# A change to a kernel

A Trainium2 kernel in raw Bass. Each change is traced through the code before it is run; then its result is given, and at the end why.

## The inputs

The reference program's inputs, by name, type and shape:

~~~text
L0_attn_x: float32 [16, 256, 128]
L0_attn_Wq: float32 [128, 128]
L0_attn_Wk: float32 [128, 128]
L0_attn_Wv: float32 [128, 128]
L0_attn_Wo: float32 [128, 128]
L0_ffn_Wr: float32 [8, 128]
L0_ffn_A: float32 [8, 64, 128]
L0_ffn_Bw: float32 [8, 128, 64]
L1_attn_Wq: float32 [128, 128]
L1_attn_Wk: float32 [128, 128]
L1_attn_Wv: float32 [128, 256]
L1_attn_Wg: float32 [128, 256]
L1_attn_Wo: float32 [256, 128]
L1_attn_gn_weight: float32 [64]
L1_ffn_Wqkv: float32 [6, 128, 3072]
L1_ffn_q_scale: float32 [6, 64]
L1_ffn_k_scale: float32 [6, 64]
L1_ffn_Wo: float32 [6, 1024, 128]
L1_ffn_ln_g: float32 [6, 128]
L1_ffn_ln_b: float32 [6, 128]
L1_ffn_W1: float32 [6, 128, 682]
L1_ffn_b1: float32 [6, 682]
L1_ffn_W2: float32 [6, 341, 128]
L1_ffn_b2: float32 [6, 128]
~~~

## The kernel

This version passes the check below. Parts that the changes do not touch are left out, as marked.

~~~python
from contextlib import ExitStack
import numpy as np
import concourse.bass as bass
from concourse import mybir
F32 = mybir.dt.float32
BF16 = mybir.dt.bfloat16
ALU = mybir.AluOpType
ACT = mybir.ActivationFunctionType
AX = mybir.AxisListType.X
P = 128
B, T, D = 16, 256, 128
PAD = 40
TILES = T // P
NEG = -1e30
EPS = 1e-5
# ... lines 16 to 18 left out
PER = CH // T
AH, AD = 16, 8
A_SCALE = 1.0 / float(np.sqrt(np.float32(AD)))
E, R = 8, 64
EC = E * R // P
RH, RK, RV = 4, 32, 64
DEPTH, WH, WD, WIN = 6, 16, 64, 32
INNER = WH * WD
HALF = 8
STEPS = TILES * (WH // HALF)
NPAIR = HALF // 2
NWIN = P // WIN
MLP = 341
MC, MG = 114, 3
COUNTED = """
ln_mean ln_centred ln_squared ln_var ln_logged ln_inverse ln_scaled
# ... lines 35 to 43 stand in the diff
w_ready w_tabled
m_shifted m_xturned m_binned m_merged m_varied m_inverse m_applied m_nturned m_normed m_up m_gelued m_made m_down m_residual
""".split()
def passed(count):
    return count + 1
def scoped(phase):
    def run(nc, sem, *args):
        with ExitStack() as stack:
            phase(nc, sem, lambda name, shape: stack.enter_context(nc.sbuf_tensor(name, shape, F32)), *args)
    return run
def program(nc, h, out):
    def sb(name, shape):
        return nc.alloc_sbuf_tensor(name, shape, F32)
    sems = {}
    def sem(name):
        if name not in sems:
            sems[name] = nc.alloc_semaphore(name)
        return sems[name]
    xT = sb("xT", [P, B + 1, PAD + T])
    ident = sb("ident", [P, P])
    mean_w = sb("mean_w", [P, P])
    norm = sb("norm", [P, B * T])
    logv = sb("logv", [P, B * T])
    eps_col = sb("eps_col", [P, 1])
    banks = nc.alloc_psum_tensor("banks", [P, 8, 512], F32)
    a_w = sb("a_w", [P, 4, P])
    a_hm = sb("a_hm", [P, 4])
    a_mask = sb("a_mask", [P, P])
    e_wr = sb("e_wr", [P, E])
    e_a = sb("e_a", [P, EC, P])
    e_b = sb("e_b", [P, EC, P])
# ... lines 75 to 85 stand in the diff
    w_v = sb("w_v", [P, WH // 2, P])
    w_o = sb("w_o", [P, WH // 2, P])
    w_base = sb("w_base", [P, 2 * TILES, 2 * WD])
    w_scl = sb("w_scl", [P, 2 * WD])
    w_tab = sb("w_tab", [P, 2 * TILES, 2 * WD])
    w_mask = sb("w_mask", [P, TILES, 2, P])
    m_w1 = sb("m_w1", [P, 2 * MG, MC])
    m_w2 = sb("m_w2", [MC, MG, P])
    m_col = sb("m_col", [P, 3 + 2 * MG])
    def load_all(sp):
        loaded = sem("loaded")
        n_loads = [0]
        def load(dst, src):
            sp.dma_start(dst, src).then_inc(loaded, 16)
            n_loads[0] += 1
        for i, b in enumerate(range(0, B, 4)):
            sp.dma_start(xT[:, b:b + 4, PAD:], h["x"][:, b:b + 4, :]).then_inc(sem(f"x_loaded{i}"), 16)
# ... lines 103 to 113 stand in the diff
        @block.sync
        def _(sp):
            for name in COUNTED:
                sp.sem_inc(sem(name), 1)
            sp.sem_inc(sem("m_residual"), NCH)
        @block.vector
        def _(dve):
            nc.vector.memset(mean_w[:], 1.0 / D)
            nc.vector.memset(eps_col[:], EPS)
            nc.vector.memset(xT[:, :, 0:PAD], 0.0)
            nc.vector.memset(xT[:, B, PAD:], 0.0)
    layer_norm(nc, sem, 0, xT, norm, logv, mean_w, eps_col, banks, load_all)
    head_attention(nc, sem, xT, norm, banks, ident, a_w, a_hm, a_mask)
# ... lines 127 to 133 stand in the diff
    layers(nc, sem, h, xT, norm, logv, banks, ident, w_qk, w_v, w_o, w_vo, w_base, w_scl, w_tab,
           w_mask, m_w1, m_w2, m_col, kept, out)
def layer_norm(nc, sem, turn, xT, norm, logv, mean_w, eps_col, banks, loads=None):
    mean_in, centred = sem("ln_mean"), sem("ln_centred")
    squared, var_in, logged = sem("ln_squared"), sem("ln_var"), sem("ln_logged")
    inverse, scaled = sem("ln_inverse"), sem("ln_scaled")
    done = NCH * turn
    def chunk(buf, c):
        return buf[:, c * CH:(c + 1) * CH]
    def of(buf):
        return buf.rearrange("p (b t) -> p b t", b=PER)
    def stream(c):
        return xT[:, c * PER:(c + 1) * PER, PAD:PAD + T]
    with nc.Block() as block:
# ... lines 148 to 152 left out
        def _(pe):
            def variance(c):
                pe.wait_ge(squared, passed(done + c + 1))
                nc.tensor.matmul(banks[:, c, :], mean_w[:], chunk(logv, c), start=True, stop=True).then_inc(var_in, 1)
# ... lines 157 to 165 left out
        def _(dve):
            def scale(c):
                dve.wait_ge(inverse, passed(done + c + 1))
                dve.wait_ge(centred, passed(done + c + 1))
                nc.vector.tensor_tensor(chunk(norm, c), chunk(norm, c), chunk(logv, c), ALU.mult).then_inc(scaled, 1)
# ... lines 171 to 179 left out
        def _(pool):
            for c in range(NCH):
                pool.wait_ge(centred, passed(done + c + 1))
                nc.gpsimd.tensor_tensor(chunk(logv, c), chunk(norm, c), chunk(norm, c), ALU.mult).then_inc(squared, 1)
        @block.scalar
        def _(act):
            nc.scalar.preload_act_table_set("natural_log_exp_and_others")
            for c in range(NCH):
                act.wait_ge(var_in, passed(done + c + 1))
                nc.scalar.activation(chunk(logv, c), banks[:, c, :], ACT.Ln, bias=eps_col[:]).then_inc(logged, 1)
                act.wait_ge(logged, passed(done + c + 1))
                nc.scalar.activation(chunk(logv, c), chunk(logv, c), ACT.Exp, scale=-0.5).then_inc(inverse, 1)
@scoped
def head_attention(nc, sem, sb, xT, norm, banks, ident, w, head_mask, mask):
    ROUNDS, LAG = 4, 3
    WIDE = 40
    xa = [sb(f"a_x{i}", [P, T]) for i in range(2)]
# ... lines 197 to 206 left out
    oT = sb("a_oT", [P, T])
    S = {n: sem("a_" + n) for n in (
        "cleared xcopy proj qmasked vproj vtaken scored masked copied maxed centred0 centred1 exped turned "
        "taken valued logged inverse odone wo_done added").split()}
# ... lines 211 to 227 left out
    with nc.Block() as block:
        @block.gpsimd
        def _(pool):
            for i in range(2):
                nc.gpsimd.memset(v[i][:], 0.0).then_inc(S["cleared"], 1)
            def copy(b, k):
                pool.wait_ge(S["vproj"], passed(b - 1))
                pool.sem_inc(sem("gate"), 1)
                nc.gpsimd.tensor_copy(xa[k][:], norm[:, bass.ds(b * T, T)]).then_inc(S["xcopy"], 1)
            for b in range(2):
                nc.gpsimd.tensor_copy(xa[b][:], norm[:, b * T:(b + 1) * T]).then_inc(S["xcopy"], 1)
# ... lines 239 to 253 left out
        def _(pe):
            def project(b, k):
                bank = 7 - k
                pe.wait_ge(S["xcopy"], passed(b + 1))
# ... lines 258 to 262 left out
                pe.sem_inc(sem("gate"), 1)
# ... lines 264 to 267 left out
            def iteration(j, k, b, n, live, more):
# ... lines 269 to 280 left out
                if live(0):
# ... lines 282 to 285 left out
                    pe.sem_inc(sem("gate"), 1)
                    for t in range(TILES):
                        for s in range(4):
                            rows = slice(32 * s, 32 * s + 32)
# ... lines 290 to 295 left out
                    pe.sem_inc(sem("gate"), 1)
                    if live(3):
                        pe.wait_ge(S["taken"], passed(n(3) * 3))
                        pe.sem_inc(sem("gate"), 1)
                    turn(0)
                    turn(1)
                if live(3):
# ... lines 303 to 307 left out
                        pe.sem_inc(sem("gate"), 1)
                        nc.tensor.matmul(banks[:, 6 + k3, :], zeros[:, 0:64].bitcast(BF16), zeros[:].bitcast(BF16),
                                         start=True, stop=False)
                    pe.sem_inc(sem("gate"), 1)
                    for t in range(TILES):
                        for add_up in range(2):
                            for s in range(4):
                                cols = slice(32 * j3, 32 * j3 + 32)
# ... lines 316 to 324 left out
                    pe.sem_inc(sem("gate"), 1)
# ... lines 326 to 330 left out
                    pe.sem_inc(sem("gate"), 1)
# ... lines 332 to 338 left out
        def _(dve):
# ... lines 340 to 343 left out
            def add(b, k):
                dve.wait_ge(S["wo_done"], passed(b + 1))
                rows = xT[:, bass.ds(b, 1), PAD:PAD + T].rearrange("p b t -> p (b t)")
                nc.vector.tensor_tensor(rows, rows, banks[:, 6 + k, 0:T], ALU.add).then_inc(S["added"], 1)
# ... lines 348 to 380 left out
        def _(act):
            nc.scalar.preload_act_table_set("natural_log_exp_and_others")
            def take_queries_keys(b, k):
                act.wait_ge(S["proj"], passed(b + 1))
                nc.scalar.activation(kT[k][:], banks[:, 7 - k, T:2 * T], ACT.Copy)
                for r in range(ROUNDS):
                    last = nc.scalar.activation(qm[k][:, r, :], banks[:, 7 - k, 0:T], ACT.Copy,
                                                scale=head_mask[:, r:r + 1])
                last.then_inc(S["qmasked"], 1)
            def take_values(b, k):
                act.wait_ge(S["vproj"], passed(b + 1))
                nc.scalar.activation(
                    v[k][:].rearrange("p t s (j x) -> p (t s) j x", x=WIDE)[:, :, :, 0:AD],
                    banks[:, 7 - k, 0:TILES * P].rearrange("p (s j d) -> p s j d", j=ROUNDS, d=AD), ACT.Copy)\
                    .then_inc(S["vtaken"], 1)
            def invert(b, k):
                act.wait_ge(S["valued"], passed(b * ROUNDS))
                nc.scalar.activation(rtotal[:], banks[:, 6 + k, T:2 * T], ACT.Ln).then_inc(S["logged"], 1)
                act.wait_ge(S["logged"], passed(b))
                nc.scalar.activation(rtotal[:], rtotal[:], ACT.Exp, scale=-1.0).then_inc(S["inverse"], 1)
            def iteration(j, k, b, n, live, more):
                j1, j2 = (j - 1) % ROUNDS, (j - 2) % ROUNDS
                def take(part):
                    act.wait_ge(S["turned"], passed(n(2) * 3 - 2 + part))
                    nc.scalar.activation(prT[j2 % 2][:].rearrange("p s a q -> p (s a q)")[:, part * 512:(part + 1) * 512],
                                         banks[:, 4 + part % 2, :], ACT.Copy).then_inc(S["taken"], 1)
# ... lines 407 to 430 left out
            act.wait_ge(S["cleared"], passed(5))
# ... lines 432 to 435 left out
def experts(nc, sem, sb, xT, norm, banks, ident, wr, ea, eb, spread, before):
# ... lines 437 to 449 left out
    gated, mixed, made, applied, added = (sem("e_gated"), sem("e_mixed"), sem("e_made"), sem("e_applied"),
                                          sem("e_added"))
    steps = [0]
    with nc.Block() as block:
        @block.tensor
        def _(pe):
# ... lines 456 to 458 left out
            nc.tensor.transpose(banks[0:E, 5, 0:B], gates[:], ident[0:B, 0:B]).then_inc(on_pe, 1)
# ... lines 460 to 464 left out
            with pe.Fori(0, B // 2) as i:
                for k in range(2):
                    b = i * 2 + k
                    pe.wait_ge(gated, passed(b + 1))
# ... lines 469 to 473 left out
                for k in range(2):
                    b = i * 2 + k
                    pe.wait_ge(made, passed(b + 1))
                    pe.wait_ge(added, passed(i * 2))
# ... lines 478 to 480 left out
        def _(dve):
# ... lines 482 to 493 left out
            link(nc.vector.tensor_reduce(rank[:], ahead[:], AX, ALU.add))
# ... lines 495 to 497 left out
            link(nc.vector.tensor_tensor(ex[:], ex[:], rank[:], ALU.mult))
            link(nc.vector.tensor_reduce(tot[:], ex[:], AX, ALU.add))
            link(nc.vector.reciprocal(tot[:], tot[:]))
            nc.vector.tensor_scalar(gates[:], ex[:], tot[:], None, ALU.mult).then_inc(on_act, 1)
# ... lines 502 to 505 left out
            with dve.Fori(0, B // 2) as i:
                for k in range(2):
                    b = i * 2 + k
                    dve.wait_ge(mixed, passed(i * 2))
                    nc.vector.tensor_tensor(bg[k][:], eb[:], gcol[:, :, bass.ds(b, 1)].broadcast_to([P, EC, P]),
                                            ALU.mult).then_inc(gated, 1)
                for k in range(2):
# ... lines 513 to 515 left out
                    nc.vector.tensor_tensor(wb[k][:], banks[:, k, 0:P], ident[:], ALU.add).then_inc(made, 1)
                for k in range(2):
                    b = i * 2 + k
                    dve.wait_ge(applied, passed(b + 1))
                    rows = xT[:, bass.ds(b, 1), PAD:PAD + T].rearrange("p b t -> p (b t)")
                    nc.vector.tensor_tensor(rows, rows, banks[:, 2 + k, 0:T], ALU.add).then_inc(added, 1)
        @block.scalar
        def _(act):
# ... lines 524 to 549 stand in the diff
        with eng.Fori(1, B // 2) as half:
            for k in range(2):
# ... lines 552 to 707 stand in the diff
           kept, out):
    N = B * STEPS
    LAG = 4
    xs = [sb(f"w_xs{t}", [P, P]) for t in range(TILES)]
    sq = sb("w_sq", [P, 2, HALF, WD])
    t1 = [sb(f"w_t1{i}", [P, 2 * HALF * WD]) for i in range(2)]
    t2 = [sb(f"w_t2{i}", [P, 2 * HALF * WD]) for i in range(2)]
    ss = [sb(f"w_ss{i}", [P, 2 * HALF]) for i in range(2)]
# ... lines 716 to 728 left out
    def slot(buf, i, rows=P):
        return buf[0:rows, i * CH:(i + 1) * CH]
# ... lines 731 to 734 left out
    bins = sb("m_bins", [P, PER * TILES, 6])
    moments = sb("m_moments", [P, PER * TILES, 2])
    spread = sb("m_spread", [P, PER * TILES])
    inverse = sb("m_inverse_std", [P, PER * TILES])
    power = sb("m_power", [P, PER * TILES])
    nm = [slot(spare1, MG + 3 + k) for k in range(2)]
    S = {n: sem("w_" + n) for n in (
        "weights mlp_weights shifted0 shifted1 fused fused_taken0 fused_taken1 qk q_squared k_squared k_rotated q_rotated sums "
        "guarded logged rnorm added normed turned q_turned k_turned u_made u_taken edged scored masked maxed centred "
        "exped totalled total_logged inverse weighted p_turned p_taken valued y_taken y_turned residual ready tabled").split()}
    stored, summed = sem("stored"), sem("summed")
# ... lines 746 to 754 left out
        def one(j, seq, live, last=False):
# ... lines 756 to 779 left out
    with nc.Block() as block:
        @block.sync
        def _(sp):
            for layer in range(DEPTH):
                sp.wait_ge(M["residual"], finished(layer, 0))
                sp.sem_inc(sem("gate"), 1)
                sp.wait_ge(S["u_made"], passed(layer * N * 2 + N))
                sp.sem_inc(sem("gate"), 1)
                for dst, name in ((w1, "m_w1"), (w2, "m_w2"), (col, "m_col")):
                    sp.dma_start(dst[:], h[name][bass.ds(layer, 1)].squeeze(0)).then_inc(S["mlp_weights"], 16)
                sp.wait_ge(S["u_made"], passed((layer + 1) * N * 2))
                sp.sem_inc(sem("gate"), 1)
                sp.wait_ge(S["tabled"], passed(layer + 1))
                sp.sem_inc(sem("gate"), 1)
                sp.wait_ge(M["residual"], finished(layer, 2))
                sp.sem_inc(sem("gate"), 1)
                if layer + 1 < DEPTH:
                    load_window_weights(sp, S["weights"], h, layer + 1, wqk, wv, wo, scl)
            for c in range(NCH):
                sp.wait_ge(summed, c + 1)
# ... lines 800 to 802 left out
        def _(pool):
            nc.gpsimd.memset(kT[:, :, 0:WIN], 0.0).then_inc(S["ready"], 1)
            nc.gpsimd.memset(floor[:, 0:1], -1e-24).then_inc(S["ready"], 1)
            nc.gpsimd.memset(floor[:, 1:2], 65536.0 * 1e-24).then_inc(S["ready"], 1)
            nc.gpsimd.memset(power[:], -0.5).then_inc(S["ready"], 1)
            pool.wait_ge(S["ready"], passed(4))
            pool.sem_inc(sem("gate"), 1)
            def one_layer(layer):
                def shift_chunk(c, k):
                    pool.wait_ge(S["residual"], passed(layer * B * TILES + 2 * TILES * (c + 1)))
                    pool.wait_ge(M["xturned"], passed(layer * NCH + c - 1))
                    pool.sem_inc(sem("gate"), 1)
                    made = (layer * (NCH - 2) + c - 2) * 2
                    for rows, back in ((slice(0, 64), 0), (slice(64, P), 1)):
# ... lines 817 to 820 left out
                        pool.sem_inc(sem("gate"), 1)
                def invert(c):
                    pool.wait_ge(M["varied"], passed(layer * NCH + c + 1))
                    pool.sem_inc(sem("gate"), 1)
                    nc.gpsimd.tensor_tensor(inverse[:], spread[:], power[:], ALU.pow).then_inc(M["inverse"], 1)
                def iteration(j, seq, n, live, final):
                    j2 = (j - 2) % STEPS
                    def add(i, name):
# ... lines 829 to 831 left out
                        nc.gpsimd.tensor_tensor(v1, v1, v2[:, :, ::-1, :], ALU.add).then_inc(S["added"], 1)
# ... lines 833 to 838 left out
                        pool.sem_inc(sem("gate"), 1)
# ... lines 840 to 865 left out
        def _(pe):
            def fuse(turn, part):
                for par in range(2):
                    if part == 1:
                        pe.wait_ge(S["fused_taken0"], passed(turn * 2 + par + 1))
                        pe.sem_inc(sem("gate"), 1)
                    rows = slice(64 * par, 64 * par + 64)
# ... lines 873 to 880 left out
                pe.sem_inc(sem("gate"), 1)
# ... lines 882 to 887 left out
                pe.sem_inc(sem("gate"), 1)
# ... lines 889 to 896 left out
            def one_layer(layer):
# ... lines 898 to 906 left out
                    pe.sem_inc(sem("gate"), 1)
# ... lines 908 to 917 left out
                    pe.sem_inc(sem("gate"), 1)
# ... lines 919 to 924 left out
                    pe.sem_inc(sem("gate"), 1)
# ... lines 926 to 935 left out
                    pe.sem_inc(sem("gate"), 1)
# ... lines 937 to 944 left out
                        pe.sem_inc(sem("gate"), 1)
# ... lines 946 to 949 left out
                def iteration(j, seq, n, live, final):
# ... lines 951 to 959 left out
                        pe.sem_inc(sem("gate"), 1)
# ... lines 961 to 967 left out
                        pe.sem_inc(sem("gate"), 1)
# ... lines 969 to 981 left out
                        pe.sem_inc(sem("gate"), 1)
# ... lines 983 to 996 left out
                        pe.sem_inc(sem("gate"), 1)
# ... lines 998 to 1014 left out
                    def scores():
# ... lines 1016 to 1019 left out
                        pe.sem_inc(sem("gate"), 1)
                        tk, hk = j1 // 2, j1 % 2
                        for par in range(2):
                            rows = slice(64 * par, 64 * par + 64)
                            bank = banks[:, 5 + par, 0:2 * P].rearrange("p (a g r) -> p g a r", a=2, r=WIN)
# ... lines 1025 to 1037 left out
                        pe.sem_inc(sem("gate"), 1)
# ... lines 1039 to 1051 left out
                        pe.sem_inc(sem("gate"), 1)
# ... lines 1053 to 1057 left out
                        pe.sem_inc(sem("gate"), 1)
# ... lines 1059 to 1114 left out
        def _(dve):
# ... lines 1116 to 1134 left out
            def one_layer(layer):
# ... lines 1136 to 1145 left out
                    dve.sem_inc(sem("gate"), 1)
# ... lines 1147 to 1162 left out
                def add_chunk(c, k):
                    dve.wait_ge(M["down"], passed(done + c + 1))
                    rows = xT[:, bass.ds(c * PER, PER), PAD:PAD + T]
# ... lines 1166 to 1170 left out
                        dve.sem_inc(sem("gate"), 1)
                        result = kept[:, bass.ds(c * PER, PER), :]
                        nc.vector.tensor_tensor(result, result, rows, ALU.add).then_inc(summed, 1)
                def iteration(j, seq, n, live, final):
# ... lines 1175 to 1207 left out
                    def add_tile():
                        dve.wait_ge(S["y_turned"], passed(tiles(layer, j, seq, 4)))
                        lo = PAD + (j // 2) * P
                        rows = xT[:, bass.ds(seq - 1, 1), lo:lo + P].rearrange("p b t -> p (b t)")
# ... lines 1212 to 1263 left out
        def _(act):
# ... lines 1265 to 1407 left out
            act.wait_ge(S["ready"], passed(3))
# ... lines 1409 to 1414 left out
def enter_layers(nc, sem, xT, norm, logv, mean_w, eps_col, banks, kept, wv, wo, wvo, base, scl, tab):
    mean_in, centred = sem("ln_mean"), sem("ln_centred")
    squared, var_in, logged = sem("ln_squared"), sem("ln_var"), sem("ln_logged")
    inverse, scaled = sem("ln_inverse"), sem("ln_scaled")
    moved, weights, tabled = sem("moved"), sem("w_weights"), sem("w_tabled")
    fused, taken0, taken1 = sem("w_fused"), sem("w_fused_taken0"), sem("w_fused_taken1")
# ... lines 1421 to 1431 left out
    with nc.Block() as block:
        @block.tensor
        def _(pe):
            def variance(c):
                pe.wait_ge(squared, passed(done + c + 1))
                nc.tensor.matmul(banks[:, c, :], mean_w[:], chunk(logv, c), start=True, stop=True).then_inc(var_in, 1)
# ... lines 1438 to 1444 left out
            pe.wait_ge(logged, passed(done + 4))
            for part in range(2):
                for par in range(2):
                    rows = slice(64 * par, 64 * par + 64)
# ... lines 1449 to 1453 left out
        def _(dve):
            def scale(c):
                dve.wait_ge(inverse, passed(done + c + 1))
                dve.wait_ge(centred, passed(done + c + 1))
                dve.wait_ge(moved, c + 1)
                nc.vector.tensor_tensor(stream(c), of(chunk(norm, c)), of(chunk(logv, c)), ALU.mult).then_inc(scaled, 1)
            dve.wait_ge(weights, 64)
            nc.vector.tensor_tensor(tab[:], base[:], scl[:].unsqueeze(1).broadcast_to([P, 2 * TILES, 2 * WD]),
                                    ALU.mult).then_inc(tabled, 1)
# ... lines 1463 to 1471 left out
            for par in range(2):
                dve.wait_ge(fused, passed(2 + par + 1))
                nc.vector.tensor_copy(fused_weights(1, par), fused_bank(1, par)).then_inc(taken1, 1)
        @block.gpsimd
        def _(pool):
            for c in range(NCH):
                pool.wait_ge(centred, passed(done + c + 1))
                nc.gpsimd.tensor_tensor(chunk(logv, c), chunk(norm, c), chunk(norm, c), ALU.mult).then_inc(squared, 1)
        @block.scalar
        def _(act):
            nc.scalar.preload_act_table_set("natural_log_exp_and_others")
            for c in range(NCH):
                act.wait_ge(var_in, passed(done + c + 1))
                nc.scalar.activation(chunk(logv, c), banks[:, c, :], ACT.Ln, bias=eps_col[:]).then_inc(logged, 1)
                act.wait_ge(logged, passed(done + c + 1))
                nc.scalar.activation(chunk(logv, c), chunk(logv, c), ACT.Exp, scale=-0.5).then_inc(inverse, 1)
            for par in range(2):
                act.wait_ge(fused, passed(par + 1))
                nc.scalar.activation(fused_weights(0, par), fused_bank(0, par), ACT.Copy).then_inc(taken0, 1)
def load_window_weights(sp, weights, h, layer, wqk, wv, wo, scl):
    def of(name):
        return h[name][bass.ds(layer, 1)] if not isinstance(layer, int) else h[name][layer:layer + 1]
    sp.dma_start(wqk[:], of("w_qk").squeeze(0)).then_inc(weights, 16)
    sp.dma_start(wv[:], of("w_v").squeeze(0)).then_inc(weights, 16)
    sp.dma_start(wo[:], of("w_o").squeeze(0)).then_inc(weights, 16)
    sp.dma_start(scl[:], of("w_scl").broadcast_to([P, 2 * WD])).then_inc(weights, 16)
def arranged(x, **w):
    f = np.float32
    h = {k: np.asarray(v) for k, v in w.items()}
    t = {}
    t["x"] = np.asarray(x).transpose(2, 0, 1)
    t["ident"] = np.eye(P, dtype=f)
    t["a_w"] = np.stack([h["L0_attn_" + n].T for n in ("Wq", "Wk", "Wv", "Wo")], 1)
    p = np.arange(P)
    t["a_hm"] = (p[:, None] // AD % 4 == np.arange(4)).astype(f)
    t["a_mask"] = np.where(p[None] <= p[:, None], 0, NEG).astype(f)
    t["e_wr"] = h["L0_ffn_Wr"].T
    t["e_a"] = h["L0_ffn_A"].reshape(EC, P, D).transpose(1, 0, 2)
    t["e_b"] = h["L0_ffn_Bw"].transpose(0, 2, 1).reshape(EC, P, D).transpose(1, 0, 2)
    t["e_spread"] = (np.arange(E * R)[None] // R == np.arange(E)[:, None]).astype(f)
    t["e_before"] = (np.arange(E)[None] < np.arange(E)[:, None]).astype(f)
    def swapped(m):
        return m.reshape(D, RH, 2, RK // 2)[:, :, ::-1].reshape(D, RH * RK)
# ... lines 1515 to 1527 stand in the diff
    half = np.arange(0, WD, 2, dtype=f)
    freq = (f(1) / f(10000) ** (half / f(WD))).astype(f)
    pos = np.arange(T, dtype=f)
    ang = (pos[:, None] * freq[None]).astype(f)
    power = ((pos - T // 2) / f(WIN // 2)).astype(f)
    scale = ((half + f(0.4 * WD)) / f(1.4 * WD)).astype(f)[None] ** power[:, None]
    cos, sin = np.cos(ang), np.sin(ang)
    tab = np.stack([np.stack([np.concatenate([cos * m, cos * m], 1) for m in (scale * f(8 * 256), 256 / scale)], 1),
                    np.stack([np.concatenate([sin * m, -sin * m], 1) for m in (scale * f(8 * 256), 256 / scale)], 1)], 1)
    t["w_base"] = tab.reshape(TILES, P, 2, 2 * WD).transpose(1, 0, 2, 3).reshape(P, 2 * TILES, 2 * WD).astype(f)
    i, j = (p % WIN)[:, None], np.arange(2 * WIN)[None]
    seen = (j >= i) & (j <= i + WIN)
    first = seen & ((j >= WIN) | (p[:, None] >= WIN))
    m = np.where(np.stack([first] + [seen] * (TILES - 1), 1), 0, NEG).reshape(P, TILES, 2, 1, WIN)
    t["w_mask"] = np.broadcast_to(m, (P, TILES, 2, NPAIR, WIN)).reshape(P, TILES, 2, P).astype(f)
# ... lines 1543 to 1546 left out
    t["w_scl"] = np.concatenate([h["L1_ffn_q_scale"], h["L1_ffn_k_scale"]], 1)
    def groups(m):
        m = m.reshape(*m.shape[:-1], 2, MLP)
        m = np.concatenate([m, np.zeros((*m.shape[:-1], MG * MC - MLP), m.dtype)], -1)
        return np.moveaxis(m.reshape(*m.shape[:-1], MG, MC), -2, -3).reshape(*m.shape[:-2], 2 * MG, MC)
    t["m_w1"] = groups(h["L1_ffn_W1"])
    w2 = h["L1_ffn_W2"]
    w2 = np.concatenate([w2, np.zeros((DEPTH, MG * MC - MLP, D), w2.dtype)], 1)
    t["m_w2"] = w2.reshape(DEPTH, MG, MC, D).transpose(0, 2, 1, 3)
    b1 = groups(h["L1_ffn_b1"])
    b1 = np.concatenate([b1, np.zeros((DEPTH, 2 * MG, P - MC), b1.dtype)], 2).transpose(0, 2, 1)
# ... lines 1558 to 1570 left out
~~~

## The check

Each version is built for the chip and then run in the instruction-level simulator with its race detector on. The run must end, and the outputs must be finite and agree with the reference within bounds. A version can fail by a data race, a semaphore race, a deadlock, NaN or inf, wrong values, a read of memory that it has not written, or a refusal by the build. The simulator fills memory that was never written with NaN and refuses most reads of bytes that still belong to an earlier tile. The race detector takes semaphore waits and drains, with what follows from them, as order. Queue order serves between TensorE's matmuls and transposes, except in the row-tile case below; on another engine it does not order a compute instruction's write after an earlier compute instruction's read, whatever the distance. It also counts as data races, when nothing orders them, two engines on one PSUM bank and 32-partition quadrant, reads included; two matmuls from different row tiles of one tiling mode into one bank and quadrant; and two Pool instructions in which different Q7 cores both read or both write the same 16 partitions, the cores being counted from each operand's start partition. A wait on an engine's compute instruction covers its earlier compute instructions. Most reads of SBUF or PSUM bytes last written under another tensor's name are refused, padding included.

## Change 1, to the kernel above

~~~diff
--- before.py
+++ after.py
@@ -35,9 +35,8 @@
 a_cleared a_xcopy a_proj a_qmasked a_vproj a_vtaken a_scored a_masked a_copied a_maxed a_centred0
 a_centred1 a_exped a_turned a_taken a_valued a_logged a_inverse a_odone a_wo_done a_added
 e_gated e_mixed e_made e_applied e_added
-r_xcopy r_qk r_vg r_qktaken r_rotated r_vgtaken r_scored r_decayed r_summed r_squared r_sums r_ssum r_inv
-r_weighted r_scaled r_kmasked
-r_gated r_turned r_took r_wo r_added r_ready
+r_xcopy r_qk0 r_qk1 r_v r_g r_taken0 r_taken1 r_rotated r_vtaken r_gtaken r_scored r_decayed r_summed r_squared
+r_ssq r_logged r_inv r_evicted r_ratio r_gated r_wo r_added r_cleared
 w_shifted0 w_shifted1 w_fused w_fused_taken0 w_fused_taken1 w_qk w_q_squared w_k_squared w_k_rotated w_q_rotated w_sums w_guarded
 w_logged w_rnorm w_added w_normed w_turned w_q_turned w_k_turned w_u_made w_u_taken w_edged w_scored w_masked w_maxed
 w_centred w_exped w_totalled w_total_logged w_inverse w_weighted w_p_turned w_p_taken w_valued w_y_taken w_y_turned w_residual
@@ -75,11 +74,10 @@
     e_spread = sb("e_spread", [E, EC * P])
     e_before = sb("e_before", [B, E, E])
     r_w = sb("r_w", [P, 4, P])
-    r_hm = sb("r_hm", [P, RH])
     r_wv = sb("r_wv", [P, RH * RV])
     r_wg = sb("r_wg", [P, RH * RV])
     r_wo = sb("r_wo", [P, 2, P])
-    r_gn = sb("r_gn", [P, RV])
+    r_gn = sb("r_gn", [P, 1])
     r_tab = sb("r_tab", [P, 2, 2, T])
     r_decay = sb("r_decay", [P, RH, T])
     w_qk = sb("w_qk", [P, 2 * INNER])
@@ -103,11 +101,10 @@
         for dst, name in ((ident, "ident"), (a_w, "a_w"), (a_hm, "a_hm"), (a_mask, "a_mask"),
                           (e_wr, "e_wr"), (e_a, "e_a"), (e_b, "e_b"), (e_spread, "e_spread"),
                           (r_w, "r_w"), (r_wv, "r_wv"), (r_wg, "r_wg"), (r_wo, "r_wo"),
-                          (r_tab, "r_tab"), (r_hm, "r_hm"), (r_decay, "r_decay"), (w_base, "w_base"),
+                          (r_tab, "r_tab"), (r_gn, "r_gn"), (r_decay, "r_decay"), (w_base, "w_base"),
                           (w_mask, "w_mask")):
             load(dst[:], h[name])
         load(e_before[:], h["e_before"].partition_broadcast(B))
-        load(r_gn[:], h["r_gn"].partition_broadcast(P))
         load_window_weights(sp, sem("w_weights"), h, 0, w_qk, w_v, w_o, w_scl)
         sp.wait_ge(loaded, 16 * n_loads[0])
     with nc.Block() as block:
@@ -127,7 +124,7 @@
     layer_norm(nc, sem, 1, xT, norm, logv, mean_w, eps_col, banks)
     experts(nc, sem, xT, norm, banks, ident, e_wr, e_a, e_b, e_spread, e_before)
     layer_norm(nc, sem, 2, xT, norm, logv, mean_w, eps_col, banks)
-    retention(nc, sem, xT, norm, logv, banks, ident, eps_col, r_w, r_wv, r_wg, r_wo, r_gn, r_tab, r_decay, r_hm)
+    retention(nc, sem, xT, norm, banks, eps_col, r_w, r_wv, r_wg, r_wo, r_gn, r_tab, r_decay)
     kept = sb("kept", [P, B, T])
     w_vo = sb("w_vo", [P, WH, P])
     enter_layers(nc, sem, xT, norm, logv, mean_w, eps_col, banks, kept, w_v, w_o, w_vo, w_base, w_scl, w_tab)
@@ -524,26 +521,24 @@
             act.wait_ge(chain, 9)
             nc.scalar.activation(ex[:], ex[:], ACT.Exp).then_inc(on_act, 1)
 @scoped
-def retention(nc, sem, sb, xT, norm, spare, banks, ident, eps_col, w, wv, wg, wo, gn, tab, decay, head_mask):
+def retention(nc, sem, sb, xT, norm, banks, eps_col, w, wv, wg, wo, gn, tab, decay):
     xa = sb("r_x", [P, T])
     rot = sb("r_rot", [P, 2, T])
     rot2 = sb("r_rot2", [P, 2, T])
-    km = sb("r_km", [P, RH, T])
     v = [sb(f"r_v{i}", [P, TILES, RH * RV]) for i in range(2)]
-    g = [sb(f"r_g{i}", [P, TILES, RH * RV]) for i in range(2)]
-    att = sb("r_att", [P, RH, 3, P])
-    osb = [sb(f"r_o{i}", [P, TILES * RH, RV]) for i in range(2)]
-    osq = sb("r_osq", [P, TILES * RH, RV])
-    ss = sb("r_ss", [P, TILES * RH])
-    rs = sb("r_rs", [P, TILES * RH])
-    power = sb("r_power", [P, TILES * RH])
+    g = [sb(f"r_g{i}", [P, 2, T]) for i in range(2)]
+    att = sb("r_att", [P, RH, 3 * P])
+    o = [sb(f"r_o{i}", [P, 2, T]) for i in range(2)]
+    squares = sb("r_squares", [P, 2 * T])
+    logs = sb("r_logs", [P, 2 * T])
+    inverse = sb("r_inverse", [P, 2, T])
+    ratio = sb("r_ratio_buf", [P, 2, T])
     oT = sb("r_oT", [P, 2, T])
-    xcopy, qk, vg, qktaken, rotated = sem("r_xcopy"), sem("r_qk"), sem("r_vg"), sem("r_qktaken"), sem("r_rotated")
-    vgtaken, scored, decayed, summed = sem("r_vgtaken"), sem("r_scored"), sem("r_decayed"), sem("r_summed")
-    squared, sums, ssum, inv = sem("r_squared"), sem("r_sums"), sem("r_ssum"), sem("r_inv")
-    weighted, scaled = sem("r_weighted"), sem("r_scaled")
-    gated, turned, took, wo_done, added = sem("r_gated"), sem("r_turned"), sem("r_took"), sem("r_wo"), sem("r_added")
-    ready, kmasked = sem("r_ready"), sem("r_kmasked")
+    head_mean = sb("r_head_mean", [P, P])
+    S = {n: sem("r_" + n) for n in (
+        "xcopy qk0 qk1 v g taken0 taken1 rotated vtaken gtaken scored decayed summed squared ssq logged inv evicted ratio "
+        "gated wo added cleared").split()}
+    QA, QB, VB, GB, SC = 0, 1, 2, 3, 4
     def pipeline(eng, iteration):
         for i in range(2):
             iteration(i, i, lambda lag: lag <= i)
@@ -552,156 +547,175 @@
                 iteration(half * 2 + k, k, lambda lag: True)
         for i in range(B, B + 2):
             iteration(i, i % 2, lambda lag: lag > i - B)
+    def flat(bank):
+        return banks[:, bank, :].rearrange("p (a t) -> p a t", a=2)
     with nc.Block() as block:
         @block.gpsimd
         def _(pool):
-            nc.gpsimd.memset(power[:], -0.5).then_inc(ready, 1)
-            pool.wait_ge(ready, passed(1))
             def iteration(i, k, live):
                 if live(0):
-                    pool.wait_ge(vg, passed(i))
+                    pool.wait_ge(S["g"], passed(i))
                     pool.sem_inc(sem("gate"), 1)
-                    nc.gpsimd.tensor_copy(xa[:], norm[:, bass.ds(i * T, T)]).then_inc(xcopy, 1)
-                    pool.wait_ge(rotated, passed(i + 1))
-                    pool.wait_ge(scored, passed(i))
-                    nc.gpsimd.tensor_tensor(km[:], rot[:, 1, :].unsqueeze(1).broadcast_to([P, RH, T]),
-                                            head_mask[:].unsqueeze(2).broadcast_to([P, RH, T]), ALU.mult)\
-                        .then_inc(kmasked, 1)
-                if live(1):
-                    pool.wait_ge(ssum, passed(i))
-                    nc.gpsimd.tensor_tensor(rs[:], ss[:], power[:], ALU.pow).then_inc(inv, 1)
+                    nc.gpsimd.tensor_copy(xa[:], norm[:, bass.ds(i * T, T)]).then_inc(S["xcopy"], 1)
+                    pool.wait_ge(S["taken0"], passed(i + 1))
+                    pool.wait_ge(S["taken1"], passed(i + 1))
+                    nc.gpsimd.tensor_tensor(rot[:], rot[:], rot2[:], ALU.add).then_inc(S["rotated"], 1)
+                if live(2):
+                    pool.wait_ge(S["inv"], passed(i - 1))
+                    pool.wait_ge(S["gtaken"], passed(i - 1))
+                    pool.wait_ge(S["gated"], passed(i - 2))
+                    nc.gpsimd.tensor_tensor(ratio[:], g[k][:], inverse[:], ALU.mult).then_inc(S["ratio"], 1)
             pipeline(pool, iteration)
         @block.tensor
         def _(pe):
             def iteration(i, k, live):
                 if live(0):
-                    pe.wait_ge(xcopy, passed(i + 1))
-                    pe.wait_ge(qktaken, passed(i * 2))
+                    pe.wait_ge(S["xcopy"], passed(i + 1))
+                    if live(1):
+                        pe.wait_ge(S["taken1"], passed(i))
                     if live(2):
-                        pe.wait_ge(took, passed(i - 2))
-                    for j in range(4):
-                        last = nc.tensor.matmul(banks[:, j % 2, (j // 2) * T:(j // 2 + 1) * T], w[:, j, :], xa[:],
+                        pe.wait_ge(S["evicted"], passed(i - 1))
+                        pe.wait_ge(S["squared"], passed(i - 1))
+                    pe.sem_inc(sem("gate"), 1)
+                    for bank in range(2):
+                        for j in range(2):
+                            last = nc.tensor.matmul(banks[:, QA + bank, j * T:(j + 1) * T], w[:, 2 * j + bank, :], xa[:],
+                                                    start=True, stop=True)
+                        last.then_inc(S[f"qk{bank}"], 1)
+                    if live(2):
+                        pe.wait_ge(S["logged"], passed(i - 1))
+                    elif live(1):
+                        pe.wait_ge(S["vtaken"], passed(i))
+                    pe.sem_inc(sem("gate"), 1)
+                    for t in range(TILES):
+                        last = nc.tensor.matmul(banks[:, VB, t * RH * RV:(t + 1) * RH * RV], xa[:, t * P:(t + 1) * P],
+                                                wv[:], start=True, stop=True)
+                    last.then_inc(S["v"], 1)
+                    if live(2):
+                        pe.wait_ge(S["added"], passed(i - 2))
+                    elif live(1):
+                        pe.wait_ge(S["gtaken"], passed(i))
+                    pe.sem_inc(sem("gate"), 1)
+                    for c in range(2):
+                        last = nc.tensor.matmul(banks[:, GB, c * T:(c + 1) * T], wg[:, c * P:(c + 1) * P], xa[:],
                                                 start=True, stop=True)
-                    last.then_inc(qk, 1)
-                    pe.wait_ge(vgtaken, passed(i * 2))
-                    if live(2):
-                        pe.wait_ge(added, passed(i - 2))
+                    last.then_inc(S["g"], 1)
+                if live(1):
+                    pe.wait_ge(S["decayed"], passed(i * 2))
+                    pe.wait_ge(S["vtaken"], passed(i))
+                    if live(0):
+                        pe.wait_ge(S["taken0"], passed(i + 1))
+                    else:
+                        pe.wait_ge(S["evicted"], passed(i - 1))
+                        pe.wait_ge(S["squared"], passed(i - 1))
+                    pe.sem_inc(sem("gate"), 1)
+                    for c in range(2):
+                        for t in range(TILES):
+                            for s in range(2):
+                                hd = 2 * c + s
+                                last = nc.tensor.matmul(
+                                    banks[64 * s:64 * s + 64, QA, c * T + t * P:(c + 1) * T],
+                                    v[1 - k][:, t, hd * RV:(hd + 1) * RV], att[:, hd, 2 * t * P:(2 + t) * P],
+                                    start=(t == 0), stop=(t == 1))
+                    last.then_inc(S["summed"], 1)
+                if live(0):
+                    pe.wait_ge(S["rotated"], passed(i + 1))
+                    if live(1):
+                        pe.wait_ge(S["decayed"], passed(i * 2))
+                    pe.sem_inc(sem("gate"), 1)
                     for t in range(TILES):
-                        cols = slice(t * RH * RV, (t + 1) * RH * RV)
-                        nc.tensor.matmul(banks[:, 2, cols], xa[:, t * P:(t + 1) * P], wv[:], start=True, stop=True)
-                        last = nc.tensor.matmul(banks[:, 3, cols], xa[:, t * P:(t + 1) * P], wg[:],
-                                                start=True, stop=True)
-                    last.then_inc(vg, 1)
+                        for hd in range(RH):
+                            rows = slice(RK * hd, RK * hd + RK)
+                            last = nc.tensor.matmul(banks[:, SC + hd, 2 * t * P:(2 + t) * P],
+                                                    rot[rows, 1, t * P:(t + 1) * P], rot[rows, 0, t * P:T],
+                                                    start=True, stop=True)
+                    last.then_inc(S["scored"], 1)
                 if live(1):
-                    pe.wait_ge(vgtaken, passed(i * 2))
-                    pe.wait_ge(decayed, passed(i * 2))
-                    pe.wait_ge(weighted, passed(i - 1))
-                    u = v[1 - k]
-                    for hd in range(RH):
-                        cols = slice(hd * RV, (hd + 1) * RV)
-                        nc.tensor.matmul(banks[:, 7, hd * RV:(hd + 1) * RV], att[:, hd, 0, :], u[:, 0, cols],
-                                         start=True, stop=True)
-                        for c in range(2):
-                            last = nc.tensor.matmul(banks[:, 7, (RH + hd) * RV:(RH + hd + 1) * RV],
-                                                    att[:, hd, 1 + c, :], u[:, c, cols], start=(c == 0), stop=(c == 1))
-                    last.then_inc(summed, 1)
+                    pe.wait_ge(S["squared"], passed(i))
+                    if live(0):
+                        pe.wait_ge(S["vtaken"], passed(i + 1))
+                    else:
+                        pe.wait_ge(S["logged"], passed(i - 1))
+                    pe.sem_inc(sem("gate"), 1)
+                    nc.tensor.matmul(banks[:, VB, :], head_mean[:], squares[:], start=True, stop=True)\
+                        .then_inc(S["ssq"], 1)
                 if live(2):
-                    pe.wait_ge(gated, passed(i - 1))
+                    pe.wait_ge(S["gated"], passed(i - 1))
                     if live(0):
-                        pe.wait_ge(qktaken, passed(i * 2 + 2))
+                        pe.wait_ge(S["gtaken"], passed(i + 1))
                     else:
-                        pe.wait_ge(took, passed(i - 2))
-                    for t in range(TILES):
-                        for c in range(2):
-                            last = nc.tensor.transpose(
-                                banks[:, 0, (c * 2 + t) * P:(c * 2 + t + 1) * P],
-                                osb[k][:, t * RH:(t + 1) * RH, :].rearrange("p h d -> p (h d)")[:, c * P:(c + 1) * P],
-                                ident[:])
-                    last.then_inc(turned, 1)
-                if live(0):
-                    pe.wait_ge(rotated, passed(i + 1))
-                    pe.wait_ge(kmasked, passed(i + 1))
-                    pe.wait_ge(decayed, passed(i * 2))
-                    for hd in range(RH):
-                        nc.tensor.matmul(banks[:, 4 + hd // 2, (hd % 2) * T:(hd % 2 + 1) * T], km[:, hd, 0:P],
-                                         rot[:, 0, :], start=True, stop=True)
-                        last = nc.tensor.matmul(banks[:, 6, hd * P:(hd + 1) * P], km[:, hd, P:2 * P],
-                                                rot[:, 0, P:2 * P], start=True, stop=True)
-                    last.then_inc(scored, 1)
-                if live(2):
-                    pe.wait_ge(took, passed(i - 1))
-                    if live(0):
-                        pe.wait_ge(vgtaken, passed(i * 2 + 2))
-                    else:
-                        pe.wait_ge(added, passed(i - 2))
+                        pe.wait_ge(S["added"], passed(i - 2))
+                    pe.sem_inc(sem("gate"), 1)
                     for c in range(2):
-                        last = nc.tensor.matmul(banks[:, 3, 0:T], wo[:, c, :], oT[:, c, :], start=(c == 0), stop=(c == 1))
-                    last.then_inc(wo_done, 1)
+                        last = nc.tensor.matmul(banks[:, GB, 0:T], wo[:, c, :], oT[:, c, :], start=(c == 0), stop=(c == 1))
+                    last.then_inc(S["wo"], 1)
+            pe.wait_ge(S["cleared"], passed(4))
             pipeline(pe, iteration)
         @block.vector
         def _(dve):
+            for s in range(2):
+                for u in range(2):
+                    nc.vector.memset(head_mean[64 * s:64 * s + 64, 64 * u:64 * u + 64], 1.0 / RV if s == u else 0.0)\
+                        .then_inc(S["cleared"], 1)
             def iteration(i, k, live):
                 if live(0):
-                    dve.wait_ge(qk, passed(i + 1))
-                    dve.wait_ge(scored, passed(i))
-                    dve.wait_ge(rotated, passed(i))
-                    nc.vector.tensor_tensor(rot[:].rearrange("p a t -> p (a t)"), banks[:, 0, :],
-                                            tab[:, 0, :, :].rearrange("p a t -> p (a t)"), ALU.mult).then_inc(qktaken, 1)
-                    nc.vector.tensor_tensor(rot2[:].rearrange("p a t -> p (a t)"), banks[:, 1, :],
-                                            tab[:, 1, :, :].rearrange("p a t -> p (a t)"), ALU.mult).then_inc(qktaken, 1)
-                    dve.wait_ge(qktaken, passed(i * 2 + 2))
-                    nc.vector.tensor_tensor(rot[:], rot[:], rot2[:], ALU.add).then_inc(rotated, 1)
-                o = osb[1 - k]
+                    dve.wait_ge(S["qk0"], passed(i + 1))
+                    if live(1):
+                        dve.wait_ge(S["scored"], passed(i))
+                    nc.vector.tensor_tensor(rot[:], flat(QA), tab[:, 0, :, :], ALU.mult).then_inc(S["taken0"], 1)
+                    dve.wait_ge(S["qk1"], passed(i + 1))
+                    if live(1):
+                        dve.wait_ge(S["rotated"], passed(i))
+                    nc.vector.tensor_tensor(rot2[:], flat(QB), tab[:, 1, :, :], ALU.mult).then_inc(S["taken1"], 1)
+                if live(2):
+                    dve.wait_ge(S["ratio"], passed(i - 1))
+                    dve.wait_ge(S["evicted"], passed(i - 1))
+                    dve.wait_ge(S["wo"], passed(i - 2))
+                    nc.vector.tensor_tensor(oT[:], o[k][:], ratio[:], ALU.mult).then_inc(S["gated"], 1)
                 if live(1):
-                    dve.wait_ge(squared, passed(i))
-                    dve.wait_ge(inv, passed(i - 1))
-                    nc.vector.tensor_reduce(ss[:], osq[:], AX, ALU.add).then_inc(sums, 1)
-                    dve.wait_ge(sums, passed(i))
-                    nc.vector.tensor_scalar(ss[:], ss[:], 1.0 / RV, EPS, ALU.mult, ALU.add).then_inc(ssum, 1)
-                    if live(2):
-                        dve.wait_ge(turned, passed(i - 2))
-                    nc.vector.tensor_tensor(o[:], banks[:, 7, :].rearrange("p (h d) -> p h d", d=RV),
-                                            gn[:].unsqueeze(1).broadcast_to([P, TILES * RH, RV]), ALU.mult)\
-                        .then_inc(weighted, 1)
+                    dve.wait_ge(S["summed"], passed(i))
+                    nc.vector.tensor_scalar(o[1 - k][:], flat(QA), gn[:], None, ALU.mult).then_inc(S["evicted"], 1)
                 if live(0):
-                    dve.wait_ge(scored, passed(i + 1))
-                    nc.vector.tensor_tensor(att[:, :, 0:2, :].rearrange("p h a q -> p h (a q)"),
-                                            banks[:, 4:6, :].rearrange("p b (h q) -> p (b h) q", q=T),
-                                            decay[:], ALU.mult).then_inc(decayed, 1)
-                    nc.vector.tensor_tensor(att[:, :, 2, :], banks[:, 6, :].rearrange("p (h q) -> p h q", q=P),
-                                            decay[:, :, 0:P], ALU.mult).then_inc(decayed, 1)
-                if live(1):
-                    dve.wait_ge(inv, passed(i))
-                    dve.wait_ge(weighted, passed(i))
-                    nc.vector.tensor_tensor(o[:], o[:], rs[:].unsqueeze(2).broadcast_to([P, TILES * RH, RV]),
-                                            ALU.mult).then_inc(scaled, 1)
-                    dve.wait_ge(scaled, passed(i))
-                    nc.vector.tensor_tensor(o[:].rearrange("p h d -> p (h d)"), o[:].rearrange("p h d -> p (h d)"),
-                                            g[1 - k][:].rearrange("p t n -> p (t n)"), ALU.mult).then_inc(gated, 1)
+                    dve.wait_ge(S["scored"], passed(i + 1))
+                    if live(1):
+                        dve.wait_ge(S["summed"], passed(i))
+                    nc.vector.tensor_tensor(att[:, :, 0:T], banks[:, SC:SC + RH, 0:T], decay[:], ALU.mult)\
+                        .then_inc(S["decayed"], 1)
+                    nc.vector.tensor_tensor(att[:, :, T:3 * P], banks[:, SC:SC + RH, T:3 * P], decay[:, :, 0:P], ALU.mult)\
+                        .then_inc(S["decayed"], 1)
                 if live(2):
-                    dve.wait_ge(wo_done, passed(i - 1))
+                    dve.wait_ge(S["wo"], passed(i - 1))
                     rows = xT[:, bass.ds(i - 2, 1), PAD:PAD + T].rearrange("p b t -> p (b t)")
-                    nc.vector.tensor_tensor(rows, rows, banks[:, 3, 0:T], ALU.add).then_inc(added, 1)
+                    nc.vector.tensor_tensor(rows, rows, banks[:, GB, 0:T], ALU.add).then_inc(S["added"], 1)
             pipeline(dve, iteration)
         @block.scalar
         def _(act):
             def iteration(i, k, live):
+                if live(2):
+                    act.wait_ge(S["ssq"], passed(i - 1))
+                    nc.scalar.activation(logs[:], banks[:, VB, :], ACT.Ln, bias=eps_col[:]).then_inc(S["logged"], 1)
+                    act.wait_ge(S["logged"], passed(i - 1))
+                    act.wait_ge(S["ratio"], passed(i - 2))
+                    nc.scalar.activation(inverse[:].rearrange("p a t -> p (a t)"), logs[:], ACT.Exp, scale=-0.5)\
+                        .then_inc(S["inv"], 1)
                 if live(0):
-                    act.wait_ge(vg, passed(i + 1))
+                    nc.scalar.preload_act_table(ACT.Silu)
+                    act.wait_ge(S["v"], passed(i + 1))
                     if live(2):
-                        act.wait_ge(gated, passed(i - 1))
-                    nc.scalar.activation(g[k][:].rearrange("p t n -> p (t n)"), banks[:, 3, :], ACT.Silu)\
-                        .then_inc(vgtaken, 1)
-                    nc.scalar.activation(v[k][:].rearrange("p t n -> p (t n)"), banks[:, 2, :], ACT.Copy)\
-                        .then_inc(vgtaken, 1)
+                        act.wait_ge(S["summed"], passed(i - 1))
+                    nc.scalar.activation(v[k][:].rearrange("p t n -> p (t n)"), banks[:, VB, :], ACT.Copy)\
+                        .then_inc(S["vtaken"], 1)
                 if live(1):
-                    act.wait_ge(summed, passed(i))
-                    act.wait_ge(ssum, passed(i - 1))
-                    nc.scalar.activation(osq[:].rearrange("p h d -> p (h d)"), banks[:, 7, :], ACT.Square)\
-                        .then_inc(squared, 1)
-                if live(2):
-                    act.wait_ge(turned, passed(i - 1))
-                    nc.scalar.activation(oT[:].rearrange("p c t -> p (c t)"), banks[:, 0, :], ACT.Copy).then_inc(took, 1)
+                    act.wait_ge(S["summed"], passed(i))
+                    if live(2):
+                        act.wait_ge(S["ssq"], passed(i - 1))
+                    nc.scalar.activation(squares[:], banks[:, QA, :], ACT.Square).then_inc(S["squared"], 1)
+                if live(0):
+                    act.wait_ge(S["g"], passed(i + 1))
+                    if live(2):
+                        act.wait_ge(S["ratio"], passed(i - 1))
+                    nc.scalar.activation(g[k][:], flat(GB), ACT.Silu).then_inc(S["gtaken"], 1)
+                    nc.scalar.preload_act_table_set("natural_log_exp_and_others")
             pipeline(act, iteration)
 @scoped
 def layers(nc, sem, sb, h, xT, spare0, spare1, banks, ident, wqk, wv, wo, wvo, base, scl, tab, mask, w1, w2, col,
@@ -1515,13 +1529,12 @@
     t["r_w"] = np.stack([h["L1_attn_Wq"], swapped(h["L1_attn_Wq"]), h["L1_attn_Wk"], swapped(h["L1_attn_Wk"])], 1)
     t["r_wv"], t["r_wg"] = h["L1_attn_Wv"], h["L1_attn_Wg"]
     t["r_wo"] = h["L1_attn_Wo"].reshape(2, P, D).transpose(1, 0, 2)
-    t["r_gn"] = h["L1_attn_gn_weight"]
+    t["r_gn"] = np.tile(h["L1_attn_gn_weight"], 2)[:, None]
     freq = (f(1) / f(10000) ** (np.arange(0, RK, 2, dtype=f) / f(RK))).astype(f)
     ang = (np.arange(T, dtype=f)[None] * freq[:, None]).astype(f)
     cos, sin = np.tile(np.cos(ang), (2 * RH, 1)), np.tile(np.concatenate([-np.sin(ang), np.sin(ang)]), (RH, 1))
     both = np.stack([cos, sin], 1)
     t["r_tab"] = np.stack([both * f(RK ** -0.5), both], 2).astype(f)
-    t["r_hm"] = (p[:, None] // RK == np.arange(RH)).astype(f)
     gamma = 1 - 2.0 ** (-5.0 - np.arange(RH))
     rel = np.arange(T)[None] - p[:, None]
     t["r_decay"] = np.where(rel[:, None] >= 0, gamma[None, :, None] ** np.maximum(rel, 0)[:, None], 0).astype(f)
~~~

### Trace

1. Hunks in the diff's order.
   - `COUNTED`: the old `r_*` names are replaced by 23 new ones.
   - Setup: `r_hm` is dropped and `r_gn` becomes `[P, 1]`.
   - `load_all`: `r_gn` is loaded plainly in place of `r_hm`, and its broadcast load goes.
   - Call site: `retention` no longer takes `logv`, `ident` or the head mask.
   - Buffers: `km`, `osb`, `osq`, `ss`, `rs` and `power` go. `o`, `squares`, `logs`, `inverse`, `ratio` and `head_mean` come. Banks are named QA=0, QB=1, VB=2, GB=3, SC=4 to 7.
   - All four compute engines' bodies are rewritten.
   - `arranged`: `r_gn` is tiled twice and `r_hm` is removed.

2. Names and loads. The 23 names in `S` all appear in `COUNTED`: xcopy, qk0, qk1, v, g, taken0, taken1, rotated, vtaken, gtaken, scored, decayed, summed, squared, ssq, logged, inv, evicted, ratio, gated, wo, added, cleared. Each starts at 1, so `passed(n)` = n + 1 is met after n increments. `np.tile(..., 2)[:, None]` on 64 values gives `[128, 1]`, which matches the tile. The large `km` (4096 bytes a partition) goes, and the new buffers are 1 to 2 KiB each, so growth is small.

3. Is `head_mean` complete before PE reads it? Four memsets of 64x64 blocks each increment `cleared`, and PE runs `pe.wait_ge(S["cleared"], passed(4))` before the pipeline. Closed. Its value 1/64 on the two diagonal blocks gives the mean square per head, because each 64-partition half holds one head.

4. Score shapes and row tiles. For `hd`, the operands sit on rows 32hd to 32hd+31 and the output is bank 4+hd. t=0 writes columns 0:256 and t=1 writes 256:384. Could two row tiles meet in one bank? Each `hd` has its own bank, so they do not. DVE then multiplies `[P, 4, 256]` and `[P, 4, 128]` slices by `decay`, with one PSUM input each, which is legal.

5. Sum matmuls. For c=0 the order is (t0,s0), (t0,s1), (t1,s0), (t1,s1). The first two start on partitions 0:64 and 64:128. The Trainium skill's PSUM page says that a start clears bits over the bank times the written quadrants, so s=1 leaves s=0's bits alone. t=1 adds columns 128:256 from `att[:, hd, 256:384]`. c=1 starts after c=0 has finished, and clearing bits keeps data. All four use K=128, so there is only one row tile.

6. Does the pipeline hang? Trip 0 has only `live(0)`: xcopy, qk, v, g; DVE makes taken0 and taken1, Pool rotates, PE scores, DVE decays.
   - Trip 1: PE's sum waits `decayed` 2, `vtaken` 1, `taken0` 2, all reachable. ACT's square waits `summed` 1. PE's `ssq` waits `squared` 1 and `vtaken` 2.
   - Trip 2: ACT starts on `ssq` 1, giving `logged` 1 and `inv` 1, which frees PE's v matmul. Pool's `ratio` needs `inv` 1, `gtaken` 1 and `gated` 0. DVE's `gated` needs `ratio` 1, `evicted` 1, `wo` 0. PE's `wo` needs `gated` 1 and `gtaken` 3; ACT's third Silu needs `ratio` 1.
   - Trip 16 has lags 1 and 2: the sum waits `evicted` 15 and `squared` 15, and `ssq` waits `logged` 15, which ACT gives at the head of trip 16. Trip 17 has only lag 2.
   No cycle appears.

7. Bank VB: v is written after `logged` i-1, copied by ACT, overwritten by `ssq` after `vtaken` i+1, and read by Ln after `ssq`. Only PE and ACT touch it, in turn. Bank GB: g, then Silu (`gtaken`), then the output matmul after `gtaken` i+1, then DVE's add, then the next g after `added` i-2. These are ordered.

8. Buffer reuse by one engine. `logs` is rewritten by Ln on trip i while trip i-1's Exp read it. Is that ordered? Ln waits `ssq` i-1; PE issued that after `squared` i-1, which ACT gave after that Exp. Closed. `o[1 - k]` is rewritten on trip i after DVE's multiply of trip i-1 read it; the new write waits `summed` i, and PE reaches that matmul after its trip i-1 wait on `gated`, count i-2, which is that multiply. Closed too.

9. Bank QA. PE writes q and k, DVE reads them (`taken0`), then PE writes the sums after `taken0` i+1. Two engines read the sums:
   - DVE: `dve.wait_ge(S["summed"], passed(i))`, then `nc.vector.tensor_scalar(o[1 - k][:], flat(QA), gn[:], ...)`, incrementing `evicted`.
   - ACT: `act.wait_ge(S["summed"], passed(i))`, on `live(2)` also `ssq` i-1, then `nc.scalar.activation(squares[:], banks[:, QA, :], ACT.Square)`, incrementing `squared`.
   Both cover all 128 partitions of bank 0.

10. Does anything order these two reads? Take trip 1, the first with sums. Before its read DVE waits on qk0 count 2, scored 1, qk1 2, rotated 1 and summed 1; none comes after ACT's Square of that trip. Before its read ACT waits on v count 2 and summed 1; neither comes after DVE's eviction. `squared` is waited on only by PE, for `ssq`, the later q and k matmuls and the drain. `evicted` is waited on by PE and by DVE's gating on the next trip. Neither semaphore reaches the other reader in time.

11. Does a middle trip differ? On trip 5 DVE's gating waits `ratio` 4, `evicted` 4 and `wo` 3. `ratio` 4 follows `inv` 4 and `gtaken` 4, both on ACT but before trip 5's Square. ACT's waits on `ssq` 4 and `summed` 5 precede DVE's eviction of trip 5. The pair stays unordered, and likewise on trip 16.

12. The removed code had a relevant wait: DVE ran `dve.wait_ge(squared, passed(i))` before its bank 7 read, which put it after ACT's Square. The rewrite has no counterpart. Read against read is no excuse: the PSUM page states that ScalarE and VectorE reading one bank and quadrant together collide, and that colliding readers mostly get wrong data. The check counts this as a data race.

13. Remaining buffers, briefly. `rot` is rewritten after `scored` i, `rot2` after `rotated` i, `att` after `summed` i, `v[k]` after `summed` i-1, `xa` after `g` i, `squares` after `ssq` i-1, `inverse` after `ratio` i-2, and `oT` after `wo` i-2. Those hold. How `preload_act_table(ACT.Silu)` behaves is not stated by the Trainium skill, and nothing rests on it.

14. Weighing: no hang, illegal operand or unwritten read was found. The one fault is in bank QA from trip 1, where DVE's eviction and ACT's Square are released by the same `summed` and nothing separates them. It recurs on every trip that has sums. The forecast is a PSUM bank conflict reported as a data race.

Verdict before the run: it fails with a data race (chance of passing: 4 in 100).

### Result

The version failed with a data race.

~~~text
PsumBankConflict: PSUM bank conflict (core 0): Activation READ(banks) and the earlier DVE READ(banks) both use PSUM bank 0, partitions 0-31, and nothing orders them: the earlier instruction is DVE instruction #417 and engine Activation is only synchronized with DVE instructions through #415.
Prior Instruction I-3477 : DVE TensorScalarPtr wait:S[r_summed]>=2 out=[dt.float32@r_o0_set:[[512, 128], [1, 512]]] in=[dt.float32@banks_set:[[4096, 128], [1, 512]], dt.float32@r_gn_set:[[1, 128], [1, 1]]] op0=AluOpType.mult reverse0=False op1=AluOpType.bypass reverse1=False apply_transpose=False is_tensor_scalar_addr=False is_scalar_tensor_tensor=False is_tensor_tensor_scan=False negate_second_output=False  update:S[r_evicted]++1
Current Instruction I-3579 : ACT Activation wait:S[r_summed]>=2 out=[dt.float32@r_squares_set:[[512, 128], [1, 512]]] in=[dt.float32@banks_set:[[4096, 128], [1, 512]], 0, 1, 0] func=ActivationFunctionType.Square  update:S[r_squared]++1
~~~

## Trying a fix

Steps 9 to 12 found this: DVE #417 is the `evicted` read, Activation I-3579 the `squared` read, both released by `r_summed` >= 2 on bank 0, with ACT synchronized only through DVE #415. The repair can order them; restoring DVE's `squared` wait does.

~~~diff
--- before.py
+++ after.py
@@ -675,4 +675,5 @@
                 if live(1):
                     dve.wait_ge(S["summed"], passed(i))
+                    dve.wait_ge(S["squared"], passed(i))
                     nc.vector.tensor_scalar(o[1 - k][:], flat(QA), gn[:], None, ALU.mult).then_inc(S["evicted"], 1)
                 if live(0):
~~~

DVE now reads bank 0 only after the same trip's Square. ACT reaches that Square needing `taken0` i+1 and earlier DVE work, never this eviction, so no cycle forms. The next Square's increment follows `summed` i+1, which PE gives after `taken0` i+2 or, on trip 16, `evicted` 15, both after the new wait. VB, GB and the score banks show no similar pair. A hidden fault in left-out lines or numerics remains a small risk. Chance of passing: 90 in 100.

The patched version passed the check.

The run bears out that ordering the two bank 0 reads clears the race and hangs nothing; the patched version was not run on a chip. The patch cures the fault. PE's `squared` waits beside `evicted` now look redundant. The forecast's "needing `taken0` i+1" is false on trip 16: with `live(0)` false, PE's sum waits `evicted` and `squared` at 15 instead. Its "reads bank 0 only after the same trip's Square" holds for the sums alone: on trips 1 to 15 DVE's `taken0` read of bank 0 comes before that Square.

## Why change 1 failed

Two engines may not use one PSUM bank and quadrant together, reads included: the Trainium skill's PSUM page gives this rule, and the message reports a case of it. That page measured ScalarE-read with VectorE-read raising the error with wrong data, so an overlap on a chip does harm. Before the change, DVE's `dve.wait_ge(squared, passed(i))` stood ahead of its bank 7 read and kept the readers apart.

The trace in hindsight. The forecast was right. Step 10 decided it by listing the waits before both reads in trip 1, and step 12 found the dropped wait. Two side counts are false. Step 1 says the names become "23 new ones": 23 stand in the list, but ten, such as `r_xcopy` and `r_summed`, were there before, so 13 are new. Step 2 says "the new buffers are 1 to 2 KiB each": `head_mean` is 128 x 4 = 512 bytes a partition, and the others are 2 KiB each. Step 9's "after `taken0` i+1" also fails on trip 16, where no q and k are written. None of these touches the verdict. The failing run does not settle step 6's freedom from deadlock, but the patched version keeps all of those waits, adds one, and ran to the end.

To carry over. When a rewrite lets two of TensorE, ScalarE and VectorE use the same PSUM bank and 32-partition quadrant, reads included, look for waits or drains that, directly or through what follows from them, put one use after the other, and check whether the removed code held them.
